# Raw-Bass fused LSTM and GRU over 128 steps, software-pipelined across five engines with hand-written semaphores

A Trainium2 kernel in raw Bass, reviewed for correctness before it was run.

## The reference

~~~python
import numpy as np
import jax
import jax.numpy as jnp
def _softmax(x, axis=-1):
    return jax.nn.softmax(x, axis=axis)
def _gelu(x):
    return jax.nn.gelu(x, approximate=True)
def _silu(x):
    return jax.nn.silu(x)
def _sigmoid(x):
    return jax.nn.sigmoid(x)
def _layernorm(x, axis=-1, eps=1e-05):
    m = jnp.mean(x, axis=axis, keepdims=True)
    v = jnp.var(x, axis=axis, keepdims=True)
    return (x - m) / jnp.sqrt(v + eps)
def _scatter_add(tgt, idx, src, axis=0):
    return tgt.at[idx].add(src)
def _segment_sum(src, seg, n):
    return jax.ops.segment_sum(src, seg, n)
kernel_name = 'mk_cond_resid_d2_seqx_r2_d85887'
def setup_inputs(seed: int=0):
    np.random.seed(seed)
    _w = jnp.asarray
    def _rec_inputs():
        import jax
        import jax.numpy as jnp
        _rk = jax.random.key(seed)
        x = -0.000125 + 0.9999 * jax.random.normal(jax.random.fold_in(_rk, 1), (32, 128, 512), jnp.float32)
        _lenS = 128 - jax.random.randint(jax.random.fold_in(_rk, 7), (32,), 0, max(1, 128 // 4) + 1, jnp.int32)
        _lenS2 = 128 - jax.random.randint(jax.random.fold_in(_rk, 8), (32,), 0, max(1, 128 // 4) + 1, jnp.int32)
        cond_1024 = -0.00493535 + 1.00056 * jax.random.normal(jax.random.fold_in(_rk, 11), (32, 512), jnp.float32)
        return (x, cond_1024)
    x, cond_1024 = _rec_inputs()
    def _L0_cond_setup():
        import jax, jax.numpy as jnp
        import numpy as np
        import math
        N, T, D, H = (64, 256, 512, 512)
        key = jax.random.key(seed)
        k1, k2, k3, k4 = jax.random.split(key, 4)
        x = jax.random.normal(k1, (N, T, D), dtype=jnp.float32)
        h0 = jax.random.normal(k2, (N, H), dtype=jnp.float32)
        Wx = jax.random.normal(k3, (D, 4 * H), dtype=jnp.float32) / math.sqrt(D)
        Wh = jax.random.normal(k4, (H, 4 * H), dtype=jnp.float32) / math.sqrt(H)
        b = jnp.zeros((4 * H,), dtype=jnp.float32)
        return {'x': x, 'h0': h0, 'Wx': Wx, 'Wh': Wh, 'b': b}
    _L0_cond_all = _L0_cond_setup()
    _L0_cond_in = {k: v for k, v in _L0_cond_all.items() if k in ('Wx', 'Wh', 'b')}
    del _L0_cond_all
    def _L1_cond_setup():
        import jax, jax.numpy as jnp
        import numpy as np
        B, T, D_IN, V_IN, E = (64, 128, 512, 512, 512)
        key = jax.random.key(seed)
        ks = jax.random.split(key, 16)
        s = 0.01
        return {'video': jax.random.normal(ks[0], (B, V_IN), jnp.float32), 'seq': jax.random.normal(ks[1], (B, T, D_IN), jnp.float32), 'W_z': jax.random.normal(ks[2], (D_IN, E), jnp.float32) * s, 'U_z': jax.random.normal(ks[3], (E, E), jnp.float32) * s, 'C_z': jax.random.normal(ks[4], (V_IN, E), jnp.float32) * s, 'b_z': jnp.zeros((E,), jnp.float32), 'W_r': jax.random.normal(ks[5], (D_IN, E), jnp.float32) * s, 'U_r': jax.random.normal(ks[6], (E, E), jnp.float32) * s, 'C_r': jax.random.normal(ks[7], (V_IN, E), jnp.float32) * s, 'b_r': jnp.zeros((E,), jnp.float32), 'W': jax.random.normal(ks[8], (D_IN, E), jnp.float32) * s, 'U': jax.random.normal(ks[9], (E, E), jnp.float32) * s, 'C': jax.random.normal(ks[10], (V_IN, E), jnp.float32) * s, 'b': jnp.zeros((E,), jnp.float32)}
    _L1_cond_all = _L1_cond_setup()
    _L1_cond_in = {k: v for k, v in _L1_cond_all.items() if k in ('W_z', 'U_z', 'C_z', 'b_z', 'W_r', 'U_r', 'C_r', 'b_r', 'W', 'U', 'C', 'b')}
    del _L1_cond_all
    return {'x': x, 'cond_1024': cond_1024, 'L0_cond_Wx': _L0_cond_in['Wx'], 'L0_cond_Wh': _L0_cond_in['Wh'], 'L0_cond_b': _L0_cond_in['b'], 'L1_cond_W_z': _L1_cond_in['W_z'], 'L1_cond_U_z': _L1_cond_in['U_z'], 'L1_cond_C_z': _L1_cond_in['C_z'], 'L1_cond_b_z': _L1_cond_in['b_z'], 'L1_cond_W_r': _L1_cond_in['W_r'], 'L1_cond_U_r': _L1_cond_in['U_r'], 'L1_cond_C_r': _L1_cond_in['C_r'], 'L1_cond_b_r': _L1_cond_in['b_r'], 'L1_cond_W': _L1_cond_in['W'], 'L1_cond_U': _L1_cond_in['U'], 'L1_cond_C': _L1_cond_in['C'], 'L1_cond_b': _L1_cond_in['b']}
def reference(x, cond_1024, L0_cond_Wx, L0_cond_Wh, L0_cond_b, L1_cond_W_z, L1_cond_U_z, L1_cond_C_z, L1_cond_b_z, L1_cond_W_r, L1_cond_U_r, L1_cond_C_r, L1_cond_b_r, L1_cond_W, L1_cond_U, L1_cond_C, L1_cond_b):
    import jax
    import jax.numpy as jnp
    def _L0_cond_ref(x, h0, Wx, Wh, b):
        import jax, jax.numpy as jnp
        import numpy as np
        import math
        N, T, D, H = (64, 256, 512, 512)
        Hdim = h0.shape[1]
        xW = jnp.einsum('ntd,dg->ntg', x, Wx) + b
        def step(carry, xw_t):
            prev_h, prev_c = carry
            a = xw_t + prev_h @ Wh
            i = jax.nn.sigmoid(a[:, :Hdim])
            f = jax.nn.sigmoid(a[:, Hdim:2 * Hdim])
            o = jax.nn.sigmoid(a[:, 2 * Hdim:3 * Hdim])
            g = jnp.tanh(a[:, 3 * Hdim:])
            next_c = f * prev_c + i * g
            next_h = o * jnp.tanh(next_c)
            return ((next_h, next_c), next_h)
        c0 = jnp.zeros_like(h0)
        _, hs = jax.lax.scan(step, (h0, c0), jnp.swapaxes(xW, 0, 1))
        return jnp.swapaxes(hs, 0, 1)
    def _L1_cond_ref(video, seq, W_z, U_z, C_z, b_z, W_r, U_r, C_r, b_r, W, U, C, b):
        import jax, jax.numpy as jnp
        import numpy as np
        B, T, D_IN, V_IN, E = (64, 128, 512, 512, 512)
        vz = video @ C_z + b_z
        vr = video @ C_r + b_r
        vh = video @ C + b
        xz = jnp.einsum('btd,de->bte', seq, W_z)
        xr = jnp.einsum('btd,de->bte', seq, W_r)
        xh = jnp.einsum('btd,de->bte', seq, W)
        def step(h, xs):
            xzt, xrt, xht = xs
            z = jax.nn.sigmoid(xzt + h @ U_z + vz)
            r = jax.nn.sigmoid(xrt + h @ U_r + vr)
            hh = jnp.tanh(xht + r * h @ U + vh)
            h_new = (1.0 - z) * h + z * hh
            return (h_new, h_new)
        h0 = jnp.zeros((seq.shape[0], U.shape[0]), seq.dtype)
        xs = (jnp.swapaxes(xz, 0, 1), jnp.swapaxes(xr, 0, 1), jnp.swapaxes(xh, 0, 1))
        _, out_t = jax.lax.scan(step, h0, xs)
        return jnp.swapaxes(out_t, 0, 1)
    x = x + _L0_cond_ref(x, cond_1024, L0_cond_Wx, L0_cond_Wh, L0_cond_b)
    x = x + _L1_cond_ref(cond_1024, x, L1_cond_W_z, L1_cond_U_z, L1_cond_C_z, L1_cond_b_z, L1_cond_W_r, L1_cond_U_r, L1_cond_C_r, L1_cond_b_r, L1_cond_W, L1_cond_U, L1_cond_C, L1_cond_b)
    return x
_drawn_inputs = setup_inputs
def setup_inputs(seed=0):
    import zlib
    import numpy as np
    out = dict(_drawn_inputs(seed))
    spreads = {'L0_cond_b': (0.0, 0.1),
     'L1_cond_b_z': (0.0, 0.8),
     'L1_cond_b_r': (0.0, 0.8),
     'L1_cond_b': (0.0, 0.1)}
    factors = {'L1_cond_W_z': 3.759,
     'L1_cond_U_z': 8.0,
     'L1_cond_C_z': 4.614,
     'L1_cond_W_r': 8.0,
     'L1_cond_U_r': 8.0,
     'L1_cond_C_r': 8.0}
    for name, (base, spread) in spreads.items():
        noise = np.random.default_rng([zlib.crc32(name.encode()), seed]).standard_normal(out[name].shape)
        drawn = base * np.exp(spread * noise) if base else spread * noise
        out[name] = jnp.asarray(drawn.astype(out[name].dtype))
    for name, factor in factors.items():
        out[name] = (out[name] * factor).astype(out[name].dtype)
    return out
~~~

## The kernel

A first version; none has passed the check yet.

The kernel runs the LSTM layer and the conditioned GRU layer as one pipeline, with the GRU two steps behind the LSTM, so the recurrence of one layer fills the gaps of the other. Activations sit as 128 partitions of (column block, batch), are transposed on the PE, and each product writes four 32-partition quadrants of one PSUM bank. Biases and the conditioning product are split into three bf16 parts and injected by a small selector matmul that also opens each accumulation group. Every engine peels its first ticks, loops over groups of four ticks, and drains the GRU at the end.

~~~python
import concourse.bass as bass
from concourse import mybir
from contextlib import ExitStack
def lstm_then_gru(nc, x, cond, wx, wh, b0, w_z, u_z, c_z, b_z, w_r, u_r, c_r, b_r, w_h, u_h, c_h, b_h, out):
    f32 = mybir.dt.float32
    bf16 = mybir.dt.bfloat16
    ALU = mybir.AluOpType
    ACT = mybir.ActivationFunctionType
    B, T, D = x.shape
    P = 128
    K = D // P
    J = P // B
    G0 = wx.shape[1] // D
    G1 = 3
    LAG = 2
    U = 4
    PARTS = 3
    assert T % U == 0 and LAG < U and J == K
    def natural(a, t):
        return a[:, bass.ds(t, 1), :].rearrange("b t (j c) -> j b (t c)", j=J)
    with ExitStack() as ctx:
        def sbuf(name, shape, dt=f32):
            return ctx.enter_context(nc.sbuf_tensor(name, shape, dt))
        def psum(name, shape, dt=f32):
            return ctx.enter_context(nc.psum_tensor(name, shape, dt))
        def sem(name):
            return ctx.enter_context(nc.semaphore(name))
        wx_sb = sbuf("wx_sb", [P, K, G0 * D])
        wh_sb = sbuf("wh_sb", [P, K, G0 * D])
        w1_sb = sbuf("w1_sb", [P, K, G1, D])
        u1_sb = sbuf("u1_sb", [P, K, G1, D])
        c1_sb = sbuf("c1_sb", [P, 2, G1, D])
        ident = sbuf("ident", [P, P])
        pick = sbuf("pick", [PARTS * B, B], bf16)
        bias0 = sbuf("bias0", [P, G0 * P])
        bias1 = sbuf("bias1", [P, G1 * P])
        part0 = sbuf("part0", [P, PARTS, G0 * P], bf16)
        part1 = sbuf("part1", [P, PARTS, G1 * P], bf16)
        inj0 = sbuf("inj0", [PARTS * B, J, G0 * P], bf16)
        inj1 = sbuf("inj1", [PARTS * B, J, G1 * P], bf16)
        rest = sbuf("rest", [P, 2, G0 * P])
        x_nat = sbuf("x_nat", [P, U, P])
        xT = sbuf("xT", [P, U, P])
        hT = sbuf("hT", [P, P])
        ifo = sbuf("ifo", [P, 3 * P])
        cand0 = sbuf("cand0", [P, P])
        ig = sbuf("ig", [P, P])
        fc = sbuf("fc", [P, P])
        cell = sbuf("cell", [P, P])
        tanh_c = sbuf("tanh_c", [P, P])
        h_nat = sbuf("h_nat", [P, 2, P])
        y_nat = sbuf("y_nat", [P, U, P])
        yT = sbuf("yT", [P, 2, P])
        gT = sbuf("gT", [P, P])
        rgT = sbuf("rgT", [P, P])
        zr = sbuf("zr", [P, 2 * P])
        rg = sbuf("rg", [P, P])
        keep = sbuf("keep", [P, P])
        cand1 = sbuf("cand1", [P, P])
        zc = sbuf("zc", [P, P])
        g_nat = sbuf("g_nat", [P, 2, P])
        o_nat = sbuf("o_nat", [P, U, P])
        ps_gates = [psum(f"ps_gates{n}", [P, G0 * P]) for n in range(2)]
        ps_zr = [psum(f"ps_zr{n}", [P, 4 * P]) for n in range(2)]
        ps_hh = [psum(f"ps_hh{n}", [P, 4 * P]) for n in range(2)]
        ps_t0 = psum("ps_t0", [P, 4 * P])
        ps_t1 = psum("ps_t1", [P, 4 * P])
        wx_in = [sem(f"wx_in{k}") for k in range(K)]
        wh_in = sem("wh_in")
        w1_in = sem("w1_in")
        u1_in = sem("u1_in")
        c1_in = [sem(f"c1_in{n}") for n in range(2)]
        bias0_in = sem("bias0_in")
        bias1_in = sem("bias1_in")
        h0_in = sem("h0_in")
        x_in = [sem(f"x_in{n}") for n in range(U)]
        inj0_in = sem("inj0_in")
        inj1_in = sem("inj1_in")
        out_done = [sem(f"out_done{n}") for n in range(U)]
        zeroed = sem("zeroed")
        consts = sem("consts")
        states_zeroed = sem("states_zeroed")
        c1_used = sem("c1_used")
        bias1_sum = sem("bias1_sum")
        split = sem("split")
        parts0 = sem("parts0")
        parts1 = sem("parts1")
        xT_ps = sem("xT_ps")
        xT_sb = sem("xT_sb")
        gates_ps = sem("gates_ps")
        cand0_done = sem("cand0_done")
        ifo_done = sem("ifo_done")
        ig_done = sem("ig_done")
        fc_done = sem("fc_done")
        cell_done = sem("cell_done")
        tanh_c_done = sem("tanh_c_done")
        h_done = sem("h_done")
        hT_ps = sem("hT_ps")
        hT_sb = sem("hT_sb")
        yT_sb = sem("yT_sb")
        y_done = sem("y_done")
        zr_ps = sem("zr_ps")
        zr_done = sem("zr_done")
        rg_done = sem("rg_done")
        keep_done = sem("keep_done")
        rgT_ps = sem("rgT_ps")
        rgT_sb = sem("rgT_sb")
        hh_ps = sem("hh_ps")
        cand1_done = sem("cand1_done")
        zc_done = sem("zc_done")
        g_done = sem("g_done")
        gT_ps = sem("gT_ps")
        gT_sb = sem("gT_sb")
        o_done = sem("o_done")
        def lstm_runs(t, edge):
            return edge != "tail"
        block = ctx.enter_context(nc.Block())
        def ticks(eng, tick):
            for n in range(U):
                tick(n, n, 0, True, n >= LAG, n)
            with eng.Fori(1, T // U) as i:
                for n in range(U):
                    tick(U * i + n, n, i, True, True, None)
            for n in range(LAG):
                tick(T + n, n, T // U, False, True, T + n)
        @block.sync
        def _(sp):
            sp.dma_start(h_nat[:, 1, :], cond.rearrange("b (j c) -> j b c", j=J)).then_inc(h0_in, 16)
            sp.dma_start(x_nat[:, 0, :], natural(x, 0)).then_inc(x_in[0], 16)
            for j in range(J):
                sp.dma_start(bias0[B * j:B * j + B, :].rearrange("b (g c) -> b g c", g=G0),
                             b0.rearrange("(o g j c) -> j o g c", o=1, g=G0, j=J)[j].to_broadcast([B, G0, P])
                             ).then_inc(bias0_in, 16)
            for k in range(K):
                sp.dma_start(wx_sb[:, k, :], wx[P * k:P * k + P, :]).then_inc(wx_in[k], 16)
            sp.dma_start(wh_sb[:], wh.rearrange("(k p) n -> p k n", p=P)).then_inc(wh_in, 16)
            for n in range(1, U):
                sp.dma_start(x_nat[:, n, :], natural(x, n)).then_inc(x_in[n], 16)
            sp.wait_ge(parts0, 1)
            for q in range(PARTS):
                for j in range(J):
                    sp.dma_start(inj0[B * q:B * q + B, j, :], part0[B * j:B * j + B, q, :]).then_inc(inj0_in, 16)
            for k in range(2):
                for g, c in enumerate((c_z, c_r, c_h)):
                    sp.dma_start(c1_sb[:, k, g, :], c[P * k:P * k + P, :]).then_inc(c1_in[0], 16)
            for g, w in enumerate((w_z, w_r, w_h)):
                sp.dma_start(w1_sb[:, :, g, :], w.rearrange("(k p) n -> p k n", p=P)).then_inc(w1_in, 16)
            sp.wait_ge(c1_used, 1)
            for k in range(2):
                for g, c in enumerate((c_z, c_r, c_h)):
                    sp.dma_start(c1_sb[:, k, g, :], c[P * (k + 2):P * (k + 3), :]).then_inc(c1_in[1], 16)
            for g, u in enumerate((u_z, u_r, u_h)):
                sp.dma_start(u1_sb[:, :, g, :], u.rearrange("(k p) n -> p k n", p=P)).then_inc(u1_in, 16)
            sp.wait_ge(parts1, 1)
            for q in range(PARTS):
                for j in range(J):
                    sp.dma_start(inj1[B * q:B * q + B, j, :], part1[B * j:B * j + B, q, :]).then_inc(inj1_in, 16)
            def tick(t, n, i, has_lstm, has_gru, static):
                if has_gru:
                    s, m = t - LAG, (n - LAG) % U
                    sp.wait_ge(o_done, s + 1)
                    sp.dma_start(natural(out, s), o_nat[:, m, :]).then_inc(out_done[m], 16)
                if has_lstm and (static is None or static + U < T):
                    sp.wait_ge(y_done, t + 1)
                    sp.dma_start(x_nat[:, n, :], natural(x, t + U)).then_inc(x_in[n], 16)
            for n in range(U):
                tick(n, n, 0, True, n >= LAG, n)
            with sp.Fori(1, T // U - 1) as i:
                for n in range(U):
                    tick(U * i + n, n, i, True, True, None)
            for t in range(T - U, T + LAG):
                tick(t, t % U, t // U, t < T, True, t)
            for n in range(U):
                sp.wait_ge(out_done[n], 16 * (T // U))
        @block.gpsimd
        def _(pool):
            nc.gpsimd.memset(ident[:], 0.0).then_inc(zeroed, 1)
            nc.gpsimd.memset(pick[:], 0.0).then_inc(zeroed, 1)
            pool.wait_ge(zeroed, 2)
            nc.gpsimd.affine_select(out=ident[:], in_=ident[:], compare_op=ALU.not_equal, fill=1.0, base=0,
                                    pattern=[[-1, P]], channel_multiplier=1).then_inc(consts, 1)
            for q in range(PARTS):
                pool.wait_ge(consts, 1 + q)
                nc.gpsimd.affine_select(out=pick[:], in_=pick[:], compare_op=ALU.not_equal, fill=1.0, base=-B * q,
                                        pattern=[[-1, B]], channel_multiplier=1).then_inc(consts, 1)
            def tick(t, n, i, has_lstm, has_gru, static):
                if has_gru:
                    s, m = t - LAG, (n - LAG) % U
                    pool.wait_ge(g_done, s + 1)
                    pool.wait_ge(y_done, s + 1)
                    if static is None or static - LAG >= U:
                        pool.wait_ge(out_done[m], 16 * (i - (1 if n < LAG else 0)))
                    nc.gpsimd.tensor_tensor(o_nat[:, m, :], y_nat[:, m, :], g_nat[:, m % 2, :], ALU.add
                                            ).then_inc(o_done, 1)
                if has_lstm:
                    pool.wait_ge(h_done, t + 1)
                    if static is None:
                        pool.wait_ge(o_done, t + 1 - U)
                    pool.wait_ge(x_in[n], 16 * (i + 1))
                    nc.gpsimd.tensor_tensor(y_nat[:, n, :], x_nat[:, n, :], h_nat[:, n % 2, :], ALU.add
                                            ).then_inc(y_done, 1)
            ticks(pool, tick)
        @block.scalar
        def _(act):
            for g, b in enumerate((b_z, b_r, b_h)):
                for j in range(J):
                    act.dma_start(bias1[B * j:B * j + B, P * g:P * g + P],
                                  b.rearrange("(o j c) -> j o c", o=1, j=J)[j].to_broadcast([B, P])
                                  ).then_inc(bias1_in, 16)
            def tick(t, n, i, has_lstm, has_gru, static):
                if has_lstm:
                    gates = ps_gates[n % 2]
                    act.wait_ge(gates_ps, t + 1)
                    if static != 0:
                        act.wait_ge(ig_done, t)
                    nc.scalar.activation(cand0[:], gates[:, 3 * P:4 * P], ACT.Tanh).then_inc(cand0_done, 1)
                    if static != 0:
                        act.wait_ge(h_done, t)
                    nc.scalar.activation(ifo[:], gates[:, 0:3 * P], ACT.Sigmoid).then_inc(ifo_done, 1)
                if has_gru:
                    s = t - LAG
                    act.wait_ge(zr_ps, s + 1)
                    if static != LAG:
                        act.wait_ge(g_done, s)
                    nc.scalar.activation(zr[:], ps_zr[n % 2][:, 0:2 * P], ACT.Sigmoid).then_inc(zr_done, 1)
                if has_lstm:
                    act.wait_ge(cell_done, t + 1)
                    nc.scalar.activation(tanh_c[:], cell[:], ACT.Tanh).then_inc(tanh_c_done, 1)
                if has_gru:
                    act.wait_ge(hh_ps, s + 1)
                    nc.scalar.activation(cand1[:], ps_hh[n % 2][:, 0:P], ACT.Tanh).then_inc(cand1_done, 1)
            ticks(act, tick)
        @block.vector
        def _(dve):
            nc.vector.memset(cell[:], 0.0).then_inc(states_zeroed, 1)
            nc.vector.memset(g_nat[:, 1, :], 0.0).then_inc(states_zeroed, 1)
            nc.vector.memset(gT[:], 0.0).then_inc(gT_sb, 1)
            steps = [0]
            def link(instruction):
                steps[0] += 1
                instruction.then_inc(split, 1)
                dve.wait_ge(split, steps[0])
            def split_parts(value, part, done, width):
                link(nc.vector.tensor_copy(part[:, 0, :], value))
                link(nc.vector.tensor_tensor(rest[:, 0, 0:width], value, part[:, 0, :], ALU.subtract))
                link(nc.vector.tensor_copy(part[:, 1, :], rest[:, 0, 0:width]))
                link(nc.vector.tensor_tensor(rest[:, 1, 0:width], rest[:, 0, 0:width], part[:, 1, :], ALU.subtract))
                nc.vector.tensor_copy(part[:, 2, :], rest[:, 1, 0:width]).then_inc(done, 1)
            dve.wait_ge(bias0_in, 16 * J)
            split_parts(bias0[:], part0, parts0, G0 * P)
            dve.wait_ge(hT_ps, 1)
            nc.vector.tensor_copy(hT[:], ps_t0[:, 0:P]).then_inc(hT_sb, 1)
            for n in range(LAG):
                dve.wait_ge(xT_ps, n + 1)
                nc.vector.tensor_copy(xT[:, n, :], ps_t0[:, 0:P]).then_inc(xT_sb, 1)
            dve.wait_ge(c1_used, 2)
            dve.wait_ge(bias1_in, 16 * G1 * J)
            link(nc.vector.tensor_tensor(bias1[:], ps_zr[0][:, 0:G1 * P], bias1[:], ALU.add))
            split_parts(bias1[:], part1, parts1, G1 * P)
            def tick(t, n, i, has_lstm, has_gru, static):
                s, m = t - LAG, (n - LAG) % U
                old_g, new_g = g_nat[:, (n + 1) % 2, :], g_nat[:, n % 2, :]
                if has_lstm:
                    if static is None or static + LAG < T:
                        dve.wait_ge(xT_ps, t + LAG + 1)
                        nc.vector.tensor_copy(xT[:, (n + LAG) % U, :], ps_t0[:, 0:P]).then_inc(xT_sb, 1)
                    dve.wait_ge(ifo_done, t + 1)
                    nc.vector.tensor_tensor(ig[:], ifo[:, 0:P], cand0[:], ALU.mult).then_inc(ig_done, 1)
                    if static == 0:
                        dve.wait_ge(states_zeroed, 2)
                    nc.vector.tensor_tensor(fc[:], ifo[:, P:2 * P], cell[:], ALU.mult).then_inc(fc_done, 1)
                    dve.wait_ge(ig_done, t + 1)
                    dve.wait_ge(fc_done, t + 1)
                    nc.vector.tensor_tensor(cell[:], ig[:], fc[:], ALU.add).then_inc(cell_done, 1)
                if has_gru:
                    dve.wait_ge(zr_done, s + 1)
                    nc.vector.tensor_tensor(rg[:], zr[:, P:2 * P], old_g, ALU.mult).then_inc(rg_done, 1)
                if has_lstm:
                    dve.wait_ge(tanh_c_done, t + 1)
                    if static is None or static >= 2:
                        dve.wait_ge(y_done, t - 1)
                    nc.vector.tensor_tensor(h_nat[:, n % 2, :], ifo[:, 2 * P:3 * P], tanh_c[:], ALU.mult
                                            ).then_inc(h_done, 1)
                if has_gru:
                    nc.vector.scalar_tensor_tensor(keep[:], zr[:, 0:P], 1.0, old_g, ALU.subtract, ALU.mult
                                                   ).then_inc(keep_done, 1)
                    dve.wait_ge(rgT_ps, s + 1)
                    nc.vector.tensor_copy(rgT[:], ps_t1[:, 0:P]).then_inc(rgT_sb, 1)
                if has_lstm:
                    dve.wait_ge(hT_ps, t + 2)
                    nc.vector.tensor_copy(hT[:], ps_t0[:, 0:P]).then_inc(hT_sb, 1)
                    dve.wait_ge(xT_sb, t + 1)
                    nc.vector.tensor_tensor(yT[:, n % 2, :], ps_t0[:, 0:P], xT[:, n, :], ALU.add).then_inc(yT_sb, 1)
                if has_gru:
                    dve.wait_ge(cand1_done, s + 1)
                    nc.vector.tensor_tensor(zc[:], zr[:, 0:P], cand1[:], ALU.mult).then_inc(zc_done, 1)
                    dve.wait_ge(zc_done, s + 1)
                    dve.wait_ge(keep_done, s + 1)
                    if static is None or static >= LAG + 2:
                        dve.wait_ge(o_done, s - 1)
                    nc.vector.tensor_tensor(new_g, zc[:], keep[:], ALU.subtract).then_inc(g_done, 1)
                    if static != T + LAG - 1:
                        dve.wait_ge(gT_ps, s + 1)
                        nc.vector.tensor_copy(gT[:], ps_t1[:, 0:P]).then_inc(gT_sb, 1)
            ticks(dve, tick)
        @block.tensor
        def _(pe):
            def lstm_product(bank, lhsT, w, k, first, last):
                for j in range(J):
                    rhs = w[:, k, :].rearrange("p (g j c) -> p j g c", g=G0, j=J)[:, j]
                    mm = nc.tensor.matmul(bank[B * j:B * j + B, :].rearrange("p (g c) -> p g c", g=G0),
                                          lhsT[:, B * k:B * k + B], rhs, start=first, stop=last)
                return mm
            def gru_product(bank, lhsT, w, g0, g1, k, last):
                for j in range(J):
                    mm = nc.tensor.matmul(bank[B * j:B * j + B, 0:P * (g1 - g0)].rearrange("p (g c) -> p g c", c=P),
                                          lhsT[:, B * k:B * k + B], w[:, k, g0:g1, P * j:P * j + P],
                                          start=False, stop=last)
                return mm
            def inject(bank, rows, c0, c1):
                for j in range(J):
                    nc.tensor.matmul(bank[B * j:B * j + B, 0:c1 - c0], pick[:], rows[:, j, c0:c1],
                                     start=True, stop=False)
            def lstm_input(n, chunks):
                if 0 in chunks:
                    inject(ps_gates[n % 2], inj0, 0, G0 * P)
                for k in chunks:
                    lstm_product(ps_gates[n % 2], xT[:, n, :], wx_sb, k, False, False)
            def gru_input(n):
                inject(ps_zr[n % 2], inj1, 0, 2 * P)
                inject(ps_hh[n % 2], inj1, 2 * P, 3 * P)
                for k in range(K):
                    gru_product(ps_zr[n % 2], yT[:, n % 2, :], w1_sb, 0, 2, k, False)
                    gru_product(ps_hh[n % 2], yT[:, n % 2, :], w1_sb, 2, 3, k, False)
            pe.wait_ge(consts, 1)
            pe.wait_ge(h0_in, 16)
            nc.tensor.transpose(ps_t0[:, 0:P], h_nat[:, 1, :], ident[:]).then_inc(hT_ps, 1)
            for n in range(LAG):
                pe.wait_ge(x_in[n], 16)
                if n == 0:
                    pe.wait_ge(hT_sb, 1)
                else:
                    pe.wait_ge(xT_sb, n)
                nc.tensor.transpose(ps_t0[:, 0:P], x_nat[:, n, :], ident[:]).then_inc(xT_ps, 1)
            pe.wait_ge(xT_sb, 1)
            pe.wait_ge(consts, 1 + PARTS)
            pe.wait_ge(inj0_in, 16 * PARTS * J)
            for k in range(K):
                pe.wait_ge(wx_in[k], 16)
                lstm_input(0, [k])
            for half in range(2):
                pe.wait_ge(c1_in[half], 16 * 2 * G1)
                for k in range(2):
                    for j in range(J):
                        kk = 2 * half + k
                        mm = nc.tensor.matmul(
                            ps_zr[0][B * j:B * j + B, 0:G1 * P].rearrange("p (g c) -> p g c", c=P),
                            hT[:, B * kk:B * kk + B], c1_sb[:, k, :, P * j:P * j + P],
                            start=(kk == 0), stop=(kk == K - 1))
                mm.then_inc(c1_used, 1)
            def tick(t, n, i, has_lstm, has_gru, static):
                s, m = t - LAG, (n - LAG) % U
                if has_lstm:
                    if static == 0:
                        pe.wait_ge(wh_in, 16)
                    pe.wait_ge(hT_sb, t + 1)
                    for k in range(K):
                        mm = lstm_product(ps_gates[n % 2], hT, wh_sb, k, False, k == K - 1)
                    mm.then_inc(gates_ps, 1)
                    if static is None or static + LAG < T:
                        pe.wait_ge(x_in[(n + LAG) % U], 16 * (i + 1 + (1 if n + LAG >= U else 0)))
                        if static == 0:
                            pe.wait_ge(xT_sb, LAG)
                        else:
                            pe.wait_ge(yT_sb, t)
                        nc.tensor.transpose(ps_t0[:, 0:P], x_nat[:, (n + LAG) % U, :], ident[:]).then_inc(xT_ps, 1)
                if has_gru:
                    if static == LAG:
                        pe.wait_ge(u1_in, 16 * G1)
                    pe.wait_ge(gT_sb, s + 1)
                    for k in range(K):
                        mm = gru_product(ps_zr[n % 2], gT, u1_sb, 0, 2, k, k == K - 1)
                    mm.then_inc(zr_ps, 1)
                ahead = has_lstm and (static is None or static + 1 < T)
                if ahead:
                    pe.wait_ge(xT_sb, t + 2)
                    if static != 0:
                        pe.wait_ge(ifo_done, t)
                    lstm_input((n + 1) % U, [0, 1])
                if has_gru:
                    pe.wait_ge(rg_done, s + 1)
                    nc.tensor.transpose(ps_t1[:, 0:P], rg[:], ident[:]).then_inc(rgT_ps, 1)
                if ahead:
                    lstm_input((n + 1) % U, [2, 3])
                if has_gru:
                    pe.wait_ge(rgT_sb, s + 1)
                    for k in range(K):
                        mm = gru_product(ps_hh[n % 2], rgT, u1_sb, 2, 3, k, k == K - 1)
                    mm.then_inc(hh_ps, 1)
                if has_lstm:
                    pe.wait_ge(h_done, t + 1)
                    if static is None or static + LAG < T:
                        pe.wait_ge(xT_sb, t + LAG + 1)
                    else:
                        pe.wait_ge(yT_sb, t)
                    nc.tensor.transpose(ps_t0[:, 0:P], h_nat[:, n % 2, :], ident[:]).then_inc(hT_ps, 1)
                if static is None or 1 <= static <= T:
                    if static == 1:
                        pe.wait_ge(w1_in, 16 * G1)
                        pe.wait_ge(inj1_in, 16 * PARTS * J)
                        pe.wait_ge(parts1, 1)
                    pe.wait_ge(yT_sb, t)
                    if static is None or static >= LAG + 1:
                        pe.wait_ge(cand1_done, s)
                    gru_input(n + 1)
                if has_gru and static != T + LAG - 1:
                    pe.wait_ge(g_done, s + 1)
                    nc.tensor.transpose(ps_t1[:, 0:P], g_nat[:, n % 2, :], ident[:]).then_inc(gT_ps, 1)
            for n in range(U):
                tick(n, n, 0, True, n >= LAG, n)
            with pe.Fori(1, T // U - 1) as i:
                for n in range(U):
                    tick(U * i + n, n, i, True, True, None)
            for t in range(T - U, T + LAG):
                tick(t, t % U, t // U, t < T, True, t)
_INS = ['x', 'cond_1024', 'L0_cond_Wx', 'L0_cond_Wh', 'L0_cond_b',
        'L1_cond_W_z', 'L1_cond_U_z', 'L1_cond_C_z', 'L1_cond_b_z',
        'L1_cond_W_r', 'L1_cond_U_r', 'L1_cond_C_r', 'L1_cond_b_r',
        'L1_cond_W', 'L1_cond_U', 'L1_cond_C', 'L1_cond_b']
def kernel(**inputs):
    import numpy as _np
    import concourse.bacc as _bacc
    from concourse import mybir as _mybir
    from concourse.bass_utils import run_bass_kernel_spmd as _run
    nc = _bacc.Bacc("TRN2", target_bir_lowering=False, num_devices=1)
    arrays, args = {}, []
    for name in _INS:
        a = _np.ascontiguousarray(inputs[name])
        arrays[f"in_{name}_dram"] = a
        args.append(nc.dram_tensor(f"in_{name}_dram", a.shape, _mybir.dt.from_np(a.dtype), kind="ExternalInput").ap())
    shape = inputs['x'].shape
    out = nc.dram_tensor("out_0_dram", shape, _mybir.dt.float32, kind="ExternalOutput").ap()
    lstm_then_gru(nc, *args, out)
    r = _run(nc, [arrays], core_ids=[0])
    return r.results[0]["out_0_dram"]
~~~

## The check

The check is the build for the chip, then a run in the instruction-level simulator with its race detector on. The run must end, and the outputs must be finite and agree with the reference within bounds. The ways it can end:

A. it passes
B. a data race: two accesses to the same memory (SBUF, PSUM or DRAM) that nothing orders, a PSUM bank conflict among them
C. a semaphore race: a wait that different increments can meet, or an increment or clear that is not ordered with a wait and can change what the wait sees
D. deadlock or hang: instructions wait on each other for ever, whether the build finds the cycle, the simulator stops, or the run times out
E. NaN or inf turns up in an output or on the way
F. wrong values: finite, but they differ from the reference by more than the check allows
G. a read of memory that was never written or still holds another tile's data, or an access out of bounds
H. the build refuses the kernel: no space, an operand or instruction that the hardware rules do not allow, or a check of the builder such as low-precision accumulation
I. the chip stops the program with an error

## The review, before the run

Here B=32, T=128, K=J=4, U=4, LAG=2. Tick t runs LSTM step t and GRU step s=t-2.

**Space.** The eight PSUM tensors take one 2 KiB bank each, which fills PSUM. SBUF comes to about 172 KiB per partition, and there are fewer than 70 semaphores.

**Layout and maths.** `natural` puts x[b,t,128j+c] at partition 32j+b, so the transposed slice `lhsT[:, B*k:B*k+B]` matches weight rows 128k+p. The gate order i,f,o,g and the z,r,h order agree with the reference. `keep` is (z-1)h, and zc-keep gives the GRU update. Reusing `hT` for cond@C is right, because h0 is cond.

**PSUM groups.** `inject` uses `start=True` per quadrant and all later products use `start=False`. Each bank and quadrant has at most one open group at a time, so the written-bits rule of the Trainium skill's PSUM page is kept.
- `ps_gates[(t+1)%2]` is rewritten after `ifo_done` ≥ t.
- `ps_zr` and `ps_hh` are rewritten after `cand1_done` ≥ s.
- `ps_t0` alternates x and h transposes behind `xT_sb` and `yT_sb`.
- `ps_t1` alternates behind `rgT_sb` and `gT_sb`.

**SBUF reuse.** These were checked and found ordered:
- `h_nat`: `y_done` ≥ t-1 and the earlier `hT_ps` wait.
- `g_nat`: `o_done` ≥ s-1 and the earlier `gT_ps` wait.
- `ifo`, `cand0` and `tanh_c`: `h_done` and `ig_done`.
- `zr` and `cand1`: `g_done` ≥ s.
- `x_nat`: refilled after `y_done` ≥ t+1.
- `o_nat`: `out_done[m]` at 16·i or 16·(i-1), with s=126 needing 496.
- `c1_sb`: refilled after `c1_used`.

Vector read-after-write pairs have a wait or a round trip through another engine. `cand0_done` is never waited on. The read of `cand0` relies on `ifo_done` coming from a later ScalarE instruction, and that engine is in order.

**DMA counts.** `bias0_in` 64, `bias1_in` 192, `inj0_in` and `inj1_in` 192, `c1_in` 96 each, `w1_in` and `u1_in` 48 all match their waits. Each `x_in[n]` and `out_done[m]` has one transfer in flight.

**Startup.** SP waits on `parts0`, `c1_used` and `parts1`. Each is reached without needing a later SP transfer.

**Tail of the loops.** This is the place that deserves the least trust. The engines do not share one loop shape. SP and PE loop with `Fori(1, T // U - 1)` and then unroll `range(T - U, T + LAG)`, so ticks 124 to 127 carry an integer `static`. ACT, Pool and Vector use `ticks`, whose loop is `eng.Fori(1, T // U)`. For them ticks 124 to 127 are still dynamic, with `static` None.

ACT and Pool have no condition that must change near T. Vector has one:
`if static is None or static + LAG < T: dve.wait_ge(xT_ps, t + LAG + 1)`.
With `static` None the guard is always true, so Vector waits for `xT_ps` ≥ 129 at t=126 and ≥ 130 at t=127.

PE has the same guard with a real `static`. It transposes x at start-up twice and in ticks 0 to 125, which is 2+126=128 increments. At 126 and 127 it correctly skips, since x_128 does not exist. No other instruction increments `xT_ps`, so the wait for 129 cannot be met.

What follows at t=126:
- Vector stops before `ig`.
- PE finishes the gates, the GRU z/r product and half of the next LSTM input, then stops at `rg_done` ≥ 125.
- ACT stops at `cell_done` ≥ 127.
- Pool stops at `g_done` ≥ 125, and SP stops at `o_done` ≥ 125.

Outputs 0 to 123 are issued and the run never ends. Reading the `Fori` end as inclusive would not help, because Vector would then wait for more still.

**Other doubts.** The builder must accept a [4,32,128] DRAM pattern against a [128,128] tile, a size-1 merge in `(t c)`, and a matmul output starting at partition 96. These look supported. Numerics are fp32 apart from the three-part bf16 bias, which keeps about 24 bits.

Chances: A 2%, B 5%, C 2%, D 82%, E 1%, F 2%, G 1%, H 4%, I 1%.

Forecast: D

## The result

The version deadlocked.

~~~text
DeadlockException: Deadlock detected!
simulate(): machine quiescent with 47 timeline(s) still parked — deadlock:
  core 0 I-2005: parked on DeviceAcquire { device: Engine { engine: PE, component: WAIT_STAGE }, role: OTHER, parts: DeviceParts { mask: 65535, mode: 0 } }
  core 0 I-2005: parked on SemWait { wait: SyncWait { sync_type: semaphore, id: 146, ant_name: Some("rg_done"), wait_mode: sem_ge_imm, wait_value: Some(125), wait_reg: None }, receive_overhead_ns: 29 }
  core 0 I-2006: parked on DeviceAcquire { device: Engine { engine: PE, component: WAIT_STAGE }, role: OTHER, parts: DeviceParts { mask: 65535, mode: 0 } }
  core 0 I-2007: parked on DeviceAcquire { device: Engine { engine: PE, component: WAIT_STAGE }, role: OTHER, parts: DeviceParts { mask: 65535, mode: 0 } }
  core 0 I-2008: parked on DeviceAcquire { device: Engine { engine: PE, component: WAIT_STAGE }, role: OTHER, parts: DeviceParts { mask: 65535, mode: 0 } }
  core 0 I-2009: parked on DeviceAcquire { device: Engine { engine: PE, component: WAIT_STAGE }, role: OTHER, parts: DeviceParts { mask: 65535, mode: 0 } }
  core 0 I-2010: parked on DeviceAcquire { device: Engine { engine: PE, component: WAIT_STAGE }, role: OTHER, parts: DeviceParts { mask: 65535, mode: 0 } }
  core 0 I-2011: parked on DeviceAcquire { device: Engine { engine: PE, component: WAIT_STAGE }, role: OTHER, parts: DeviceParts { mask: 65535, mode: 0 } }
  core 0 I-2012: parked on DeviceAcquire { device: Engine { engine: PE, component: WAIT_STAGE }, role: OTHER, parts: DeviceParts { mask: 65535, mode: 0 } }
  core 0 I-2015: parked on DeviceAcquire { device: Engine { engine: PE, component: ISSUE_QUEUE }, role: OTHER, parts: DeviceParts { mask: 65535, mode: 0 } }
  core 0 I-2015: parked on DeviceAcquire { device: Engine { engine: PE, component: SEQ }, role: OTHER, parts: DeviceParts { mask: 65535, mode: 0 } }
  core 0 I-203: parked on SemWait { wait: SyncWait { sync_type: semaphore, id: 156, ant_name: Some("o_done"), wait_mode: sem_ge_imm, wait_value: Some(125), wait_reg: None }, receive_overhead_ns: 0 }
  core 0 I-294: parked on SemWait { wait: SyncWait { sync_type: semaphore, id: 153, ant_name: Some("g_done"), wait_mode: sem_ge_reg, wait_value: None, wait_reg: Some("Pool_tmp_269") }, receive_overhead_ns: 8 }
  core 0 I-424: parked on SemWait { wait: SyncWait { sync_type: semaphore, id: 137, ant_name: Some("cell_done"), wait_mode: sem_ge_reg, wait_value: None, wait_reg: Some("Activation_tmp_413") }, receive_overhead_ns: 8 }
[cut]
~~~

## The repair

A later version passed the same check. Against the failing version:

~~~diff
--- before.py
+++ after.py
@@ -112,17 +112,15 @@
         gT_ps = sem("gT_ps")
         gT_sb = sem("gT_sb")
         o_done = sem("o_done")
-        def lstm_runs(t, edge):
-            return edge != "tail"
         block = ctx.enter_context(nc.Block())
         def ticks(eng, tick):
             for n in range(U):
                 tick(n, n, 0, True, n >= LAG, n)
-            with eng.Fori(1, T // U) as i:
+            with eng.Fori(1, T // U - 1) as i:
                 for n in range(U):
                     tick(U * i + n, n, i, True, True, None)
-            for n in range(LAG):
-                tick(T + n, n, T // U, False, True, T + n)
+            for t in range(T - U, T + LAG):
+                tick(t, t % U, t // U, t < T, True, t)
         @block.sync
         def _(sp):
             sp.dma_start(h_nat[:, 1, :], cond.rearrange("b (j c) -> j b c", j=J)).then_inc(h0_in, 16)
@@ -163,13 +161,7 @@
                 if has_lstm and (static is None or static + U < T):
                     sp.wait_ge(y_done, t + 1)
                     sp.dma_start(x_nat[:, n, :], natural(x, t + U)).then_inc(x_in[n], 16)
-            for n in range(U):
-                tick(n, n, 0, True, n >= LAG, n)
-            with sp.Fori(1, T // U - 1) as i:
-                for n in range(U):
-                    tick(U * i + n, n, i, True, True, None)
-            for t in range(T - U, T + LAG):
-                tick(t, t % U, t // U, t < T, True, t)
+            ticks(sp, tick)
             for n in range(U):
                 sp.wait_ge(out_done[n], 16 * (T // U))
         @block.gpsimd
@@ -194,7 +186,7 @@
                                             ).then_inc(o_done, 1)
                 if has_lstm:
                     pool.wait_ge(h_done, t + 1)
-                    if static is None:
+                    if static is None or static >= U:
                         pool.wait_ge(o_done, t + 1 - U)
                     pool.wait_ge(x_in[n], 16 * (i + 1))
                     nc.gpsimd.tensor_tensor(y_nat[:, n, :], x_nat[:, n, :], h_nat[:, n % 2, :], ALU.add
@@ -416,13 +408,7 @@
                 if has_gru and static != T + LAG - 1:
                     pe.wait_ge(g_done, s + 1)
                     nc.tensor.transpose(ps_t1[:, 0:P], g_nat[:, n % 2, :], ident[:]).then_inc(gT_ps, 1)
-            for n in range(U):
-                tick(n, n, 0, True, n >= LAG, n)
-            with pe.Fori(1, T // U - 1) as i:
-                for n in range(U):
-                    tick(U * i + n, n, i, True, True, None)
-            for t in range(T - U, T + LAG):
-                tick(t, t % U, t // U, t < T, True, t)
+            ticks(pe, tick)
 _INS = ['x', 'cond_1024', 'L0_cond_Wx', 'L0_cond_Wh', 'L0_cond_b',
         'L1_cond_W_z', 'L1_cond_U_z', 'L1_cond_C_z', 'L1_cond_b_z',
         'L1_cond_W_r', 'L1_cond_U_r', 'L1_cond_C_r', 'L1_cond_b_r',
~~~

## Which parts matter

Each of these was run through the same check:

- only the part of the repair at lines 115 to 116 (from `def lstm_runs(t, edge):`) of the failing version: deadlocked, as before
- only the part of the repair at lines 121 to 125 (from `with eng.Fori(1, T // U) as i:`) of the failing version: passed the check
- only the part of the repair at lines 166 to 172 (from `for n in range(U):`) of the failing version: was refused by the build ("IndexError: For AP AP { tensor: Py(0x7f27da69ff60), offset: Int(0), ap: BoxedI64Pairs([[65536, 32], [512, 128], [1, 512]]), const_val: None, runtime_checks: RuntimeChecks(None), dep_tracking_offset: None }, index DynSlice(start=RuntimeValue(val=BinaryOp(left=RuntimeValue(val=BinaryOp(left=RuntimeValue(val=RegisterHandles(handles=(RegisterHandle(name="SP_SP_ticks_fori_123_i_snap_126", engine=SP),)), min_val=1, max_val=31, guaranteed_mod_val=0, out_of_modulus=1), right=RuntimeValue(val=4, min_val=4, max_val=4, guaranteed_mod_val=0, out_of_modulus=4), op=mu")
- only the part of the repair at lines 197 to 197 (from `if static is None:`) of the failing version: deadlocked, as before
- only the part of the repair at lines 419 to 425 (from `for n in range(U):`) of the failing version: deadlocked, as before

## Why

**The fault.** The helper `ticks`, used by ScalarE, GpSimd and Vector, loops with `with eng.Fori(1, T // U) as i:`. With T=128 and U=4, `i` runs from 1 to 31. The refused variant confirms the range: it prints `min_val=1, max_val=31` for that loop on SP. So ticks 4 to 127 are all emitted with `static` set to None. PE and SP have their own copies, which stop at `T // U - 1` and unroll ticks 124 to 129 with an integer `static`.

On Vector the guard `if static is None or static + LAG < T:` is therefore true in every looped tick. It emits `dve.wait_ge(xT_ps, t + LAG + 1)`, which asks for 129 at t=126. PE applies the same condition with static=126. Since 126+2 is not below 128, it skips the transpose, because there is no x_128. PE's increments of `xT_ps` are 2 at start-up and one in each of ticks 0 to 125, 128 in all. No instruction is left that could raise the count, so this is an unmeetable wait rather than a cycle.

**How the message comes about.** In Vector's code that wait stands first in tick 126, before the instructions that increment `ig_done`, `fc_done`, `cell_done` and `rg_done`, and before the subtract that increments `g_done`. The others then stop in the same tick, where s=124:
- PE does the recurrent gates, the z/r product and `lstm_input((n + 1) % U, [0, 1])`. It then waits for `rg_done` at s+1=125; Vector has given 124. The tool prints 125 as an immediate.
- ScalarE waits for `cell_done`, by the code at t+1=127.
- GpSimd waits for `g_done`, by the code at 125. Both of these print as register waits, so both engines are still inside their loop.
- SP waits for `o_done` at 125, printed as an immediate.

**The repair.** The part at lines 121 to 125, run alone, passes. It shortens the shared loop and unrolls `range(T - U, T + LAG)`, so Vector sees static=126 and 127 and drops both waits. This is a cure: the transpose, the copy out of `ps_t0` and the wait are now skipped together.

The rest does not remove the fault:
- `lstm_runs` is never called. Deleting it alone still deadlocks.
- Line 197 alone still deadlocks. In the failing version GpSimd never has an LSTM tick with an integer `static` of U or more. With the new tail it restores `pool.wait_ge(o_done, t + 1 - U)` in ticks 124 to 127. The passing part ran without it. There the order already follows: GpSimd waits for `g_done` at s+1, and Vector waited for `o_done` at s-1 = t-3 before that increment, and t+1-U is also t-3.
- SP's copy, replaced alone by the faulty helper, is refused at build. With i=31 and n=0, `natural(x, t + U)` reaches index 128 of a 128-long axis.
- PE's copy, replaced alone, still deadlocks. By the code, PE would then ask at t=126 for `x_in[0]` at 16·33=528, while 32 loads give 512.

With the helper corrected, the SP and PE parts only remove duplicate text.

**Not settled.** The printed list is cut and shows no line for Vector, so its wait on `xT_ps` is derived from counts. The parked lines of the PE-only variant are not shown.

## On a chip

A chip would hang too: the semaphore can never reach the value Vector waits for, so the run would end in a timeout. This rests on the increment counts in the code and on the Trainium skill's page on debugging hangs, which lists unsatisfiable semaphore waits as a cause; no chip run is shown.

## The review in hindsight

The review was right, and the step that decided it was comparing loop shapes across engines: "The engines do not share one loop shape." It then asked which engine has a condition that must change near T and counted both sides: "2+126=128 increments" against waits for 129 and 130. Its predicted stops (`rg_done` 125, `cell_done`, `g_done`, `o_done` 125) agree with the printed waits.

One side figure is off. The SBUF total given as "about 172 KiB per partition" sums from the declared shapes to about 164 KiB. The conclusion that it fits is unaffected.

## What to carry to other kernels

When engines each carry their own copy of a peeled and looped schedule, compare first and last trips and the value of every "is this tick static" flag engine by engine. A guard of the form "dynamic, or not yet near the end" leaves out the end ticks only if the loop stops before the end begins. For each semaphore, add up all increments over the whole run and compare the total with the largest value any wait asks for. After moving ticks from a loop to an unrolled tail, reread each condition that tests for the loop form, since it may now choose differently.
